# A change to a kernel

A Trainium2 kernel in Tile for eight cores. Each change is traced through the code before it is run; then its result is given, and at the end why.

## The kernel

This version passes the check below. Lines that stand in the diff are not repeated here, as marked.

~~~python
import numpy as np
import ml_dtypes
import concourse.bass as bass
from concourse import mybir
AF = mybir.ActivationFunctionType
OP = mybir.AluOpType
AX = mybir.AxisListType
BF = mybir.dt.bfloat16
F32 = mybir.dt.float32
F16 = mybir.dt.float16
I16 = mybir.dt.int16
N_CORES = 8
GROUPS = [list(range(N_CORES))]
SHARD = ("core_a", "core_b", "hbm")
L, H, I, NS, LK = 1024, 256, 704, 64, 128
HC = H // N_CORES
IC = I // N_CORES
MAGIC = 1.5 * 2.0**32
FP_ONE = 2.0**14
def input_shard_spec():
    return {
        "L0_attn_u": (SHARD, None, None),
        "L0_attn_D": (SHARD,),
        "L0_attn_log_dt": (SHARD,),
        "L0_attn_W_re": (SHARD, None),
        "L0_attn_W_im": (SHARD, None),
        "L0_ffn_w_gate": (SHARD, None),
        "L0_ffn_w_up": (SHARD, None),
        "L0_ffn_w_down": (SHARD, None),
    }
def _constants():
# ... lines 32 to 43 stand in the diff
    out = outs[0]
    ident_np, kr_np, halves_np = _constants()
    ident_d = nc.inline_tensor(ident_np, name="cident")
    kr_d = nc.inline_tensor(kr_np, name="ckr")
    halves_d = nc.inline_tensor(halves_np, name="chalves")
    groups = [(0, 2), (2, 2), (4, 2), (6, 1), (7, 1)]
    NG = len(groups)
# ... lines 51 to 58 stand in the diff
        wd_all = keep.tile([128, 6, 8, HC], BF, name="wd_all")
        xa = keep.tile([128, 8, 8, HC], BF, name="xa")
        s_all = keep.tile([128, 8, 8, HC], BF, name="s_all")
# ... lines 62 to 75 stand in the diff
        nc.sync.dma_start(out=wgu[:, 1, :], in_=ins["L0_ffn_w_up"][:, :])
        xin = ins["L0_attn_u"][0].rearrange("(j p) c -> p j c", p=128)
        S.dma_start(out=x[:, 0:4, :], in_=xin[:, 0:4, :])
        S.dma_start(out=x[:, 4:8, :], in_=xin[:, 4:8, :])
        nc.sync.dma_start(out=idj[:], in_=ident_d[:, :])
# ... lines 81 to 91 stand in the diff
        G.dma_start(out=dd[:, :], in_=ins["L0_attn_D"][:].unsqueeze(0))
        m23 = 1.5 * 2.0**23
        m23c = keep.tile([128, 1], F32, name="m23c")
        V.memset(m23c[:], m23)
        zero = keep.tile([HC, 128], BF, name="zero")
        V.memset(zero[:], 0.0)
        e0 = keep.tile([1, 8], BF, name="e0")
        V.memset(e0[:], 0.0)
        V.memset(e0[:, 0:1], 1.0)
        dpad = keep.tile([1, HC, 16], BF, name="dpad")
        V.memset(dpad[:], 0.0)
        wdT = keep.tile([128, 3, 2, HC], BF, name="wdT")
        V.memset(wdT[:], 0.0)
        hq = [keep.tile([128, 2, 736], BF, name=f"hq{i}") for i in range(2)]
        for i in range(2):
            V.memset(hq[i][:, :, I:736], 0.0)
        for t in (0, 2):
            nc.sync.dma_start(out=kp[:, 128 * t : 128 * t + 128], in_=zero[:])
        pat = "p (b k e) -> p b k e"
        with tc.collective(
            replica_groups=GROUPS,
# ... lines 113 to 119 stand in the diff
                r1 = work.tile([128, nb], F32, name=f"r1{tag}")
                rs = work.tile([128, nb, 2], BF, name=f"rs{tag}")
                t16 = work.tile([128, n], F16, name=f"t16{tag}")
                V.tensor_reduce(
# ... lines 124 to 244 stand in the diff
                        pr[:, i, :], lhsT=flip, rhs=xn[:, j : j + 2, :].rearrange("p a b -> p (a b)"),
                        start=True, stop=True,
# ... lines 247 to 384 stand in the diff
                )
                cc.wait_inc(cc.sems[4 + g], inc, acquire=[every[g][:]])
                for t in range(n):
                    j = j0 + t
                    nc.sync.dma_start(
# ... lines 390 to 413 stand in the diff
~~~

## The check

Each version is built for the chip and then run in the instruction-level simulator with its race detector on. The run must end, and the outputs must be finite and agree with the reference within bounds. A version can fail by a data race, a semaphore race, a deadlock, NaN or inf, wrong values, a read of memory that it has not written, or a refusal by the build. The simulator fills memory that was never written with NaN and refuses most reads of bytes that still belong to an earlier tile. Tile gives a tile its slot at its first write; tiles of one tag take their slots in the order in which the code first writes them, while other ready work may be reordered; a deadlock over slots is found when the kernel is built. The race detector takes semaphore waits and drains, with what follows from them, as order. Queue order serves between TensorE's matmuls and transposes, except in the row-tile case below; on another engine it does not order a compute instruction's write after an earlier compute instruction's read, whatever the distance. It also counts as data races, when nothing orders them, two engines on one PSUM bank and 32-partition quadrant, reads included; two matmuls from different row tiles of one tiling mode into one bank and quadrant; and two Pool instructions in which different Q7 cores both read or both write the same 16 partitions, the cores being counted from each operand's start partition. A wait on an engine's compute instruction covers its earlier compute instructions. Most reads of SBUF or PSUM bytes last written under another tensor's name are refused, padding included.

## Change 1, to the kernel above

~~~diff
--- before.py
+++ after.py
@@ -32,12 +32,14 @@
     ident = np.concatenate([np.eye(128), np.eye(128)[::-1]], axis=1).astype(ml_dtypes.bfloat16)
     mul = np.concatenate([np.arange(16), 16 * np.arange(8), 16 * np.arange(8)])
     ph = np.array([[0.25] * 24 + [0.5] * 8, [0.0] * 16 + [0.5] * 8 + [0.75] * 8])
-    kr = np.zeros((HC + 2, HC, 32), np.float32)
-    kr[np.arange(HC), np.arange(HC)] = mul
-    kr[HC], kr[HC + 1] = ph[0], ph[1]
-    halves = np.zeros((2, 128), np.float32)
-    halves[0, :64], halves[1, 64:] = 1.0, 1.0
-    return ident, kr.reshape(HC + 2, -1), halves
+    kr = np.zeros((3 * HC + 2, HC, 32))
+    for i in range(3):
+        kr[HC * i + np.arange(HC), np.arange(HC)] = mul
+    kr[3 * HC], kr[3 * HC + 1] = ph[0], ph[1]
+    halves = np.zeros((2, 2, 128))
+    halves[0, 0, :64], halves[1, 0, 64:] = 1.0, 1.0
+    bf = ml_dtypes.bfloat16
+    return ident, kr.reshape(3 * HC + 2, -1).astype(bf), halves.reshape(2, -1).astype(bf)
 def kernel(tc, ins, outs):
     nc = tc.nc
     V, S, T, G = nc.vector, nc.scalar, nc.tensor, nc.gpsimd
@@ -51,8 +53,7 @@
     with (
         tc.sbuf_pool(name="keep", bufs=1) as keep,
         tc.sbuf_pool(name="work", bufs=2) as work,
-        tc.psum_pool(name="psa", bufs=2) as psa,
-        tc.psum_pool(name="psb", bufs=1) as psb,
+        tc.psum_pool(name="ps", bufs=2) as ps,
         tc.tile_pool(name="dram", bufs=1, space=bass.MemoryType.DRAM) as dram,
     ):
         wgu_all = keep.tile([128, 4, 8, IC], BF, name="wgu_all")
@@ -62,14 +63,14 @@
         every = [keep.tile([128, 8, n * H], BF, name=f"every{g}") for g, (_, n) in enumerate(groups)]
         kp = dram.tile([HC, 384], BF, name="kp")
         idj = keep.tile([128, 256], BF, name="idj")
-        kr = keep.tile([HC + 2, HC * 32], F32, name="kr")
-        kl = keep.tile([HC + 2, 128], F32, name="kl")
+        kr = keep.tile([3 * HC + 2, HC * 32], BF, name="kr")
+        kl = keep.tile([3 * HC + 2, 2, 128], BF, name="kl")
         x = keep.tile([128, 8, H], BF, name="x")
         wgu = keep.tile([IC, 2, H], BF, name="wgu")
         wd = keep.tile([2 * HC, 352], BF, name="wd")
         wri = keep.tile([HC, 2, 2, NS], BF, name="wri")
-        ldt = keep.tile([HC, 1], BF, name="ldt")
-        lam = keep.tile([HC, 2, 2, NS], BF, name="lam")
+        ldt = keep.tile([3 * HC, 1], BF, name="ldt")
+        lam = keep.tile([3 * HC, 2, 2, NS], BF, name="lam")
         dd = keep.tile([1, HC], BF, name="dd")
         S.preload_act_table_set("natural_log_exp_and_others")
         nc.sync.dma_start(out=wgu[:, 0, :], in_=ins["L0_ffn_w_gate"][:, :])
@@ -81,11 +82,12 @@
         ident, flip = idj[:, 0:128], idj[:, 128:256]
         nc.sync.dma_start(out=wd[:, :], in_=ins["L0_ffn_w_down"][:, :].rearrange("r (h k) -> (r h) k", h=2))
         nc.sync.dma_start(out=kr[:], in_=kr_d[:, :])
-        G.dma_start(out=ldt[:, :], in_=ins["L0_attn_log_dt"][:].unsqueeze(1))
+        for i in range(3):
+            G.dma_start(out=ldt[HC * i : HC * i + HC, :], in_=ins["L0_attn_log_dt"][:].unsqueeze(1))
         for i, nm in enumerate(("L0_attn_Lambda_re", "L0_attn_Lambda_im")):
-            src = ins[nm][:].unsqueeze(0).unsqueeze(0).to_broadcast([HC, 2, NS])
-            G.dma_start(out=lam[:, i], in_=src)
-        G.dma_start(out=kl[HC : HC + 2, :], in_=halves_d[:, :])
+            src = ins[nm][:].unsqueeze(0).unsqueeze(0).to_broadcast([3 * HC, 2, NS])
+            S.dma_start(out=lam[:, i], in_=src)
+        G.dma_start(out=kl[3 * HC :].rearrange("p a b -> p (a b)"), in_=halves_d[:, :])
         for d in range(2):
             G.dma_start(out=wri[:, 0, d, :], in_=ins["L0_attn_W_re"][:, :])
             G.dma_start(out=wri[:, 1, d, :], in_=ins["L0_attn_W_im"][:, :])
@@ -113,7 +115,7 @@
             shared_outs=[wgu_all[:], wd_all[:], xa[:], s_all[:]] + [e[:] for e in every],
             sems=4 + NG,
         ) as cc:
-            def codes(src, p, n, tag):
+            def codes(src, p, n, tag, dsts):
                 nb = n // 16
                 am = work.tile([128, nb], F32, name=f"am{tag}")
                 sc = work.tile([128, nb, 2], BF, name=f"sc{tag}")
@@ -124,121 +126,110 @@
                     am[:p], src.rearrange("p (b j) -> p b j", j=16), axis=AX.X, op=OP.max,
                     apply_absolute_value=True,
                 )
+                yield
                 V.tensor_scalar(
                     sc[:p], am[:p].unsqueeze(2).to_broadcast([p, nb, 2]),
                     FP_ONE / 6.0, FP_ONE * 1e-12, OP.mult, OP.max,
                 )
+                yield
                 V.reciprocal(r1[:p], sc[:p, :, 0])
+                yield
                 V.tensor_copy(rs[:p], r1[:p].unsqueeze(2).to_broadcast([p, nb, 2]))
+                yield
                 V.tensor_tensor(
                     t16[:p].rearrange(pat, k=8, e=2), src.rearrange(pat, k=8, e=2),
                     rs[:p].unsqueeze(2).to_broadcast([p, nb, 8, 2]), OP.mult,
                 )
+                yield
                 ti = t16[:p].bitcast(I16)
                 V.tensor_scalar(ti, ti, MAGIC, MAGIC, OP.add, OP.subtract)
-                return t16, sc
-            def scaled(dst, t16, sc, p):
-                nb = sc.shape[1]
-                V.tensor_tensor(
-                    dst.rearrange(pat, k=8, e=2), t16.rearrange(pat, k=8, e=2),
-                    sc.unsqueeze(2).to_broadcast([p, nb, 8, 2]), OP.mult,
-                )
+                yield
+                m = n // len(dsts)
+                for i, dst in enumerate(dsts):
+                    V.tensor_tensor(
+                        dst.rearrange(pat, k=8, e=2),
+                        t16[:p, i * m : (i + 1) * m].rearrange(pat, k=8, e=2),
+                        sc[:p, i * m // 16 : (i + 1) * m // 16].unsqueeze(2).to_broadcast(
+                            [p, m // 16, 8, 2]
+                        ),
+                        OP.mult,
+                    )
+                    yield
+            def weave(steps, fill):
+                fill = list(fill)
+                for _ in steps:
+                    if fill:
+                        fill.pop(0)()
+                for f in fill:
+                    f()
             wguq = keep.tile([IC, 2 * H], BF, name="wguq")
-            t16, sc = codes(wgu[:].rearrange("p a b -> p (a b)"), IC, 2 * H, "w1")
-            scaled(wguq[:], t16[:IC], sc[:IC], IC)
             wguT = keep.tile([128, 4, IC], BF, name="wguT")
-            pt = psb.tile([128, 4, IC], BF, name="tp")
-            for kt in range(2):
-                for gu in range(2):
-                    T.transpose(
-                        pt[:, 2 * kt + gu, :],
-                        wguq[:, gu * H + kt * 128 : gu * H + kt * 128 + 128],
-                        ident[:IC, :IC],
-                    )
-            S.copy(wguT[:], pt[:])
-            inc0 = cc.remote_dma_broadcast_einops(
-                wgu_all[:], wguT[:], remote_sem=cc.sems[0], repeat="R p a m -> S p a R m"
-            )
-            cc.wait_inc(cc.sems[0], inc0, acquire=[wgu_all[:]])
+            wdq = keep.tile([2 * HC, 352], BF, name="wdq")
             st = keep.tile([128, 8, 6], F32, name="st")
             ag = keep.tile([128, 8, 2], F32, name="ag")
             rstd = keep.tile([128, 8], F32, name="rstd")
             nmr = keep.tile([128, 8], F32, name="nmr")
             xn = keep.tile([128, 8, H], BF, name="xn")
             xs = keep.tile([128, 8, 8, HC], BF, name="xs")
-            for q in range(2):
-                js = range(4 * q, 4 * q + 4)
-                jq = slice(4 * q, 4 * q + 4)
-                for j in js:
-                    V.bn_stats(st[:, j, :], x[:, j, :])
-                for j in js:
-                    V.bn_aggr(ag[:, j, :], st[:, j, :])
-                V.tensor_scalar(rstd[:, jq], ag[:, jq, 1], 1e-5, None, OP.add)
-                S.activation(rstd[:, jq], rstd[:, jq], AF.Ln)
-                S.activation(rstd[:, jq], rstd[:, jq], AF.Exp, scale=-0.5)
-                V.scalar_tensor_tensor(
-                    nmr[:, jq], ag[:, jq, 0], -1.0, rstd[:, jq], OP.mult, OP.mult
-                )
-                for j in js:
-                    S.activation(
-                        xn[:, j, :], x[:, j, :], AF.Identity,
-                        bias=nmr[:, j : j + 1], scale=rstd[:, j : j + 1],
-                    )
-            NK = HC * 32
-            dt = keep.tile([HC, 1], F32, name="dt")
-            nl = keep.tile([HC, 128], F32, name="nl")
-            lamf = lam[:].rearrange("p i a b -> p i (a b)")
-            S.activation(dt[:], ldt[:], AF.Exp)
-            S.activation(nl[:], lamf[:, 0, :], AF.Exp)
-            G.tensor_scalar(kl[:HC, :], lamf[:, 1, :], 1.0 / (2 * np.pi), dt[:, 0:1], OP.mult, OP.mult)
-            G.tensor_scalar(nl[:], nl[:], dt[:, 0:1], None, OP.mult)
-            pth = psa.tile([128, 3, 512], F32, name="big")
-            pdc = psa.tile([128, 3, 512], F32, name="big")
-            for q in range(2):
-                cq = slice(512 * q, 512 * q + 512)
-                T.matmul(pth[:, q, :], lhsT=kl[:], rhs=kr[:, cq], start=True, stop=True)
-                T.matmul(pdc[:, q, :], lhsT=nl[:], rhs=kr[:HC, cq], start=True, stop=True)
+            xq = keep.tile([128, 8, H], BF, name="xq")
+            xqT = keep.tile([128, 2, 8, 128], BF, name="xqT")
+            dt = keep.tile([3 * HC, 1], F32, name="dt")
+            kv = keep.tile([3 * HC, 2, 128], F32, name="kv")
+            kres = keep.tile([3 * HC, 2, 128], F32, name="kres")
             mag = keep.tile([128, 2, 512], F16, name="mag")
             rnd = keep.tile([128, 2, 512], F32, name="rnd")
             rr = keep.tile([128, 2, 512], F32, name="rr")
             sn = keep.tile([128, 2, 512], F16, name="sn")
-            S.activation(rnd[:], pth[:, 0:2, :], AF.Identity, bias=m23c[:, 0:1])
-            S.activation(mag[:], pdc[:, 0:2, :], AF.Exp, scale=-1.0)
-            V.scalar_tensor_tensor(rr[:], rnd[:], m23, pth[:, 0:2, :], OP.subtract, OP.subtract)
-            S.preload_act_table_set("silu_and_others")
-            S.activation(sn[:], rr[:], AF.Sin, scale=-6.2831845)
-            wdq = keep.tile([2 * HC, 352], BF, name="wdq")
-            t16, sc = codes(wd[:], 2 * HC, 352, "w2")
-            scaled(wdq[:], t16[: 2 * HC], sc[: 2 * HC], 2 * HC)
-            pt2 = psb.tile([128, 3, 2 * HC], BF, name="ob")
-            for c, w in enumerate((128, 128, 96)):
-                T.transpose(pt2[:w, c, :], wdq[:, 128 * c : 128 * c + w], ident[: 2 * HC, : 2 * HC])
-            for c0, c1, w in ((0, 2, 128), (2, 3, 96)):
-                S.copy(
-                    wdT[:w, c0:c1], pt2[:w, c0:c1].rearrange("p c (r h) -> p c h r", h=2)
-                )
-            inc1 = cc.remote_dma_broadcast_einops(
-                wd_all[:], wdT[:].rearrange("p c h r -> p (c h) r"),
-                remote_sem=cc.sems[1], repeat="R p a m -> S p a R m",
-            )
-            xq = keep.tile([128, 8, H], BF, name="xq")
-            xqT = keep.tile([128, 2, 8, 128], BF, name="xqT")
-            for g in range(2):
-                t16, sc = codes(
-                    xn[:, 4 * g : 4 * g + 4, :].rearrange("p a b -> p (a b)"), 128, 4 * H, "x"
-                )
-                scaled(
-                    xq[:, 4 * g : 4 * g + 4, :].rearrange("p a b -> p (a b)"), t16[:], sc[:], 128
-                )
-                px = psb.tile([128, 2, 4, 128], BF, name="tp")
+            z = keep.tile([128, HC, 32], BF, name="z")
+            v12 = keep.tile([128, HC, 2, 8], BF, name="v12")
+            vv = keep.tile([128, HC, 8], BF, name="vv")
+            taps = keep.tile([8, HC, 16], BF, name="taps")
+            toep = keep.tile([128, HC, 256], BF, name="toep")
+            sa = keep.tile([128, 8, 8, HC], BF, name="sa")
+            def stat(j):
+                return lambda: V.bn_stats(st[:, j, :], x[:, j, :])
+            def aggr(q):
+                def f():
+                    for j in range(4 * q, 4 * q + 4):
+                        V.bn_aggr(ag[:, j, :], st[:, j, :])
+                return f
+            def ln_scale(q):
+                jq = slice(4 * q, 4 * q + 4)
+                def f():
+                    V.tensor_scalar(rstd[:, jq], ag[:, jq, 1], 1e-5, None, OP.add)
+                    S.activation(rstd[:, jq], rstd[:, jq], AF.Ln)
+                    S.activation(rstd[:, jq], rstd[:, jq], AF.Exp, scale=-0.5)
+                return f
+            def ln_shift(q):
+                jq = slice(4 * q, 4 * q + 4)
+                return lambda: V.scalar_tensor_tensor(
+                    nmr[:, jq], ag[:, jq, 0], -1.0, rstd[:, jq], OP.mult, OP.mult
+                )
+            def norm_dve(j):
+                V.tensor_scalar(
+                    xn[:, j, :], x[:, j, :], ag[:, j, 0:1], rstd[:, j : j + 1], OP.subtract, OP.mult
+                )
+            def norm_act(j):
+                S.activation(
+                    xn[:, j, :], x[:, j, :], AF.Identity,
+                    bias=nmr[:, j : j + 1], scale=rstd[:, j : j + 1],
+                )
+            def x_codes(g):
+                gj = slice(4 * g, 4 * g + 4)
+                return codes(
+                    xn[:, gj, :].rearrange("p a b -> p (a b)"), 128, 4 * H, "x",
+                    [xq[:, gj, :].rearrange("p a b -> p (a b)")],
+                )
+            def x_transpose(g):
+                px = ps.tile([128, 2, 4, 128], BF, name="tp")
                 for j in range(4):
                     for kt in range(2):
                         T.transpose(
-                            px[:, kt, j, :], xq[:, 4 * g + j, 128 * kt : 128 * kt + 128], ident[:]
+                            px[:, kt, j, :], xq[:, 4 * g + j, 128 * kt : 128 * kt + 128], ident
                         )
-                S.copy(xqT[:, :, 4 * g : 4 * g + 4, :], px[:])
-            for q in range(2):
-                pr = psa.tile([128, 3, 512], F32, name="big")
+                return lambda: S.copy(xqT[:, :, 4 * g : 4 * g + 4, :], px[:])
+            def x_flip(q):
+                pr = ps.tile([128, 2, 512], F32, name="big")
                 for i in range(2):
                     j = 4 * q + 2 * i
                     T.matmul(
@@ -247,138 +238,76 @@
                     )
                 S.copy(
                     xs[:, :, 4 * q : 4 * q + 4, :].rearrange("p s j c -> p j s c"),
-                    pr[:, 0:2, :].rearrange("p a b -> p (a b)").rearrange(
-                        "p (j s c) -> p j s c", j=4, s=8
-                    ),
-                )
-            inc2 = cc.remote_dma_broadcast_einops(
-                xa[:].rearrange("p r j c -> p r (j c)"), xs[:].rearrange("p s j c -> p s (j c)"),
-                remote_sem=cc.sems[2], rearrange="R P S F -> S P R F",
-            )
-            cc.wait_inc(cc.sems[1], inc1, acquire=[wd_all[:]])
-            cc.wait_inc(cc.sems[2], inc2, acquire=[xa[:]])
-            z = keep.tile([128, HC, 32], BF, name="z")
-            V.tensor_tensor(
-                z[:].rearrange("p h m -> p (h m)"), mag[:].rearrange("p a b -> p (a b)"),
-                sn[:].rearrange("p a b -> p (a b)"), OP.mult,
-            )
-            pw = psb.tile([128, 2, HC], BF, name="ob")
-            for q in range(2):
-                T.transpose(
-                    pw[:, q, :], wri[:, q].rearrange("p a b -> p (a b)"), ident[:HC, :HC]
-                )
-            v12 = keep.tile([128, HC, 2, 8], BF, name="v12")
-            vv = keep.tile([128, HC, 8], BF, name="vv")
-            V.tensor_tensor(
-                v12[:], z[:, :, 16:32].rearrange("p h (q a) -> p h q a", q=2),
-                pw[:].rearrange("p q h -> p h q").unsqueeze(3).to_broadcast([128, HC, 2, 8]), OP.mult,
-            )
-            V.tensor_tensor(vv[:], v12[:, :, 0, :], v12[:, :, 1, :], OP.add)
-            G.tensor_copy(dpad[:, :, 0], dd[:])
-            pk = psb.tile([8, HC, 16], F32, name="ob")
-            T.matmul(
-                pk[:].rearrange("p h b -> p (h b)"), lhsT=e0[:],
-                rhs=dpad[:].rearrange("p h b -> p (h b)"), start=True, stop=False,
-            )
-            for h in range(HC):
-                T.matmul(
-                    pk[:, h, :], lhsT=vv[:, h, :], rhs=z[:, h, 0:16], start=False, stop=h == HC - 1
-                )
-            taps = keep.tile([8, HC, 16], BF, name="taps")
-            S.copy(taps[:], pk[:])
-            kpv = kp[:]
-            nc.sync.dma_start(
-                out=kpv.rearrange("h (t a b) -> t a h b", t=3, a=8)[1], in_=taps[:]
-            )
-            toep = keep.tile([128, HC, 256], BF, name="toep")
-            for i in range(2):
-                nc.sync.dma_start(
-                    out=toep[:, 16 * i : 16 * i + 16, :],
-                    in_=bass.AP(
-                        kpv.tensor, kpv.offset + 16 * i * 384 + 1, [[1, 128], [384, 16], [1, 256]]
-                    ),
-                )
-            sa = keep.tile([128, 8, 8, HC], BF, name="sa")
-            def convolve():
-                for i in range(2):
-                    pc = psa.tile([128, 3, 512], F32, name="big")
-                    pcf = pc[:].rearrange("p a b -> p (a b)")[:, 0:1024]
-                    pcv = pcf.rearrange("p (h b j) -> p h b j", h=16, b=8)
-                    for hh in range(16):
-                        h = 16 * i + hh
-                        T.matmul(
-                            pcv[:, hh], lhsT=toep[:, h, 0:128], rhs=xa[:, :, :, h],
-                            start=True, stop=False,
-                        )
-                        T.matmul(
-                            pcv[:, hh, :, 1:8], lhsT=toep[:, h, 128:256], rhs=xa[:, :, 0:7, h],
-                            start=False, stop=True,
-                        )
-                    S.copy(
-                        sa[:, :, :, 16 * i : 16 * i + 16].rearrange("p b j h -> p (b j) h"),
-                        pcf.rearrange("p (h f) -> p f h", h=16),
-                    )
-                inc = cc.remote_dma_broadcast_einops(
-                    s_all[:].rearrange("p r j c -> p r (j c)"),
-                    sa[:].rearrange("p s j c -> p s (j c)"),
-                    remote_sem=cc.sems[3], rearrange="R P S F -> S P R F",
-                )
-                cc.wait_inc(cc.sems[3], inc, acquire=[s_all[:]])
-            hs, pos = {}, {}
-            def stage_a(g):
+                    pr[:].rearrange("p a b -> p (a b)").rearrange("p (j s c) -> p j s c", j=4, s=8),
+                )
+            hs, pos, gts, gtu = {}, {}, {}, {}
+            def stage_a(g, t):
                 j0, n = groups[g]
-                hh = hs[g] = work.tile([128, 2, I], BF, name="hh")
-                for t in range(n):
-                    pg = psa.tile([128, 3, 512], F32, name="big")
+                for half, name in ((0, "sg"), (1, "up")):
+                    pg = ps.tile([128, 2, 512], F32, name="big")
                     pgf = pg[:].rearrange("p a b -> p (a b)")
                     for kt in range(2):
-                        wv = wgu_all[:, 2 * kt : 2 * kt + 2].rearrange("p a r m -> p (a r m)")
-                        for c0, c1 in ((0, 512), (512, 1024), (1024, 1408)):
+                        wv = wgu_all[:, 2 * kt + half].rearrange("p r m -> p (r m)")
+                        for c0, c1 in ((0, 512), (512, I)):
                             T.matmul(
                                 pgf[:, c0:c1], lhsT=xqT[:, kt, j0 + t, :], rhs=wv[:, c0:c1],
                                 start=kt == 0, stop=kt == 1,
                             )
-                    sg = work.tile([128, I], BF, name="sg")
-                    up = work.tile([128, I], BF, name="up")
-                    S.activation(sg[:], pgf[:, 0:I], AF.Silu)
-                    S.copy(up[:], pgf[:, I : 2 * I])
-                    V.tensor_tensor(hh[:, t, :], sg[:], up[:], OP.mult)
+                    dst = work.tile([128, I], BF, name=name)
+                    if half == 0:
+                        S.activation(dst[:], pgf[:, 0:I], AF.Silu)
+                        gts[g, t] = dst
+                    else:
+                        S.copy(dst[:], pgf[:, 0:I])
+                        gtu[g, t] = dst
+            def hprod(g, t):
+                def f():
+                    if g not in hs:
+                        hs[g] = keep.tile([128, groups[g][1], I], BF, name=f"hh{g}")
+                    V.tensor_tensor(hs[g][:, t, :], gts[g, t][:], gtu[g, t][:], OP.mult)
+                return f
             def stage_b(g):
                 n = groups[g][1]
-                t16, sc = codes(
-                    hs[g][:].rearrange("p a b -> p (a b)")[:, 0 : n * I], 128, n * I, f"h{n}"
-                )
-                for t in range(n):
-                    scaled(
-                        hq[g % 2][:, t, 0:I], t16[:, t * I : (t + 1) * I],
-                        sc[:, 44 * t : 44 * t + 44], 128,
-                    )
+                return codes(
+                    hs[g][:].rearrange("p a b -> p (a b)")[:, 0 : n * I], 128, n * I, f"h{n}",
+                    [hq[g % 2][:, t, 0:I] for t in range(n)],
+                )
             def stage_c(g):
                 n = groups[g][1]
-                po = pos[g] = psb.tile([128, 2, H], F32, name="ob")
+                po = pos[g] = ps.tile([128, 2, H], F32, name="ob")
+                hTs = []
                 for t in range(n):
-                    ph = psb.tile([128, 6, 128], BF, name="tp")
+                    ph = ps.tile([128, 6, 128], BF, name="tp")
                     for c in range(6):
                         k0 = 352 * (c % 2) + 128 * (c // 2)
                         T.transpose(ph[:, c, :], hq[g % 2][:, t, k0 : k0 + 128], ident)
                     hT = work.tile([128, 6, 128], BF, name="hT")
                     S.copy(hT[:], ph[:])
+                    hTs.append(hT)
+                for t in range(n):
                     for c in range(6):
                         T.matmul(
-                            po[:, t, :], lhsT=hT[:, c, :],
+                            po[:, t, :], lhsT=hTs[t][:, c, :],
                             rhs=wd_all[:, c].rearrange("p r m -> p (r m)"),
                             start=c == 0, stop=c == 5,
                         )
+                gs = pos[g] = keep.tile([128, n, H], BF, name=f"gs{g}")
+                S.activation(gs[:], po[:, 0:n], AF.Silu)
             def stage_d(g):
                 j0, n = groups[g]
-                gs = work.tile([128, n, H], BF, name=f"gs{n}")
-                S.activation(gs[:], pos[g][:, 0:n], AF.Silu)
-                ob = work.tile([128, n, H], BF, name=f"obuf{n}")
+                gs = pos[g]
+                ob = keep.tile([128, n, H], BF, name=f"ob{g}")
                 gv = gs[:].rearrange("p j (r c) -> p j r c", r=8)
-                V.tensor_tensor(
-                    gv, gv, s_all[:, :, j0 : j0 + n, :].rearrange("p r j c -> p j r c"), OP.mult
-                )
-                V.tensor_tensor(ob[:], gs[:], x[:, j0 : j0 + n, :], OP.add)
+                def mul():
+                    V.tensor_tensor(
+                        gv, gv, s_all[:, :, j0 : j0 + n, :].rearrange("p r j c -> p j r c"), OP.mult
+                    )
+                def add():
+                    V.tensor_tensor(ob[:], gs[:], x[:, j0 : j0 + n, :], OP.add)
+                    send(g, ob)
+                return [mul, add]
+            def send(g, ob):
+                j0, n = groups[g]
                 inc = cc.remote_dma_broadcast_einops(
                     every[g][:], ob[:].rearrange("p a b -> p (a b)"),
                     remote_sem=cc.sems[4 + g], repeat="R p f -> S p R f",
@@ -390,24 +319,180 @@
                         out=out[:, 128 * j : 128 * j + 128, :].rearrange("r p c -> p r c"),
                         in_=every[g][:, :, t * H : (t + 1) * H],
                     )
-            stage_a(0)
-            stage_b(0)
-            stage_a(1)
-            stage_c(0)
-            convolve()
-            stage_b(1)
-            stage_a(2)
-            stage_c(1)
-            stage_d(0)
-            stage_b(2)
-            stage_a(3)
-            stage_c(2)
-            stage_d(1)
-            stage_b(3)
-            stage_a(4)
-            stage_c(3)
-            stage_d(2)
-            stage_b(4)
-            stage_c(4)
-            stage_d(3)
-            stage_d(4)
+            def convolve(i):
+                pc = ps.tile([128, 2, 512], F32, name="big")
+                pcf = pc[:].rearrange("p a b -> p (a b)")
+                pcv = pcf.rearrange("p (h b j) -> p h b j", h=16, b=8)
+                for hh in range(16):
+                    h = 16 * i + hh
+                    T.matmul(
+                        pcv[:, hh], lhsT=toep[:, h, 0:128], rhs=xa[:, :, :, h], start=True, stop=False
+                    )
+                    T.matmul(
+                        pcv[:, hh, :, 1:8], lhsT=toep[:, h, 128:256], rhs=xa[:, :, 0:7, h],
+                        start=False, stop=True,
+                    )
+                S.copy(
+                    sa[:, :, :, 16 * i : 16 * i + 16].rearrange("p b j h -> p (b j) h"),
+                    pcf.rearrange("p (h f) -> p f h", h=16),
+                )
+            ET = mybir.EngineType
+            order = tc.manual_schedule(engines={ET.PE, ET.Activation, ET.DVE, ET.Pool})
+            with order:
+                lamf = lam[:].rearrange("p i a b -> p i (a b)")
+                S.activation(dt[:], ldt[:], AF.Exp)
+                S.activation(kv[:, 1, :], lamf[:, 0, :], AF.Exp)
+                G.tensor_scalar(
+                    kv[:, 0, :], lamf[:, 1, :], 1.0 / (2 * np.pi), dt[:, 0:1], OP.mult, OP.mult
+                )
+                G.tensor_scalar(kv[:, 1, :], kv[:, 1, :], dt[:, 0:1], None, OP.mult)
+                G.tensor_copy(kl[: 3 * HC], kv[:])
+                G.tensor_tensor(kres[:], kv[:], kl[: 3 * HC], OP.subtract)
+                for i in (1, 2):
+                    G.tensor_copy(kl[HC * i : HC * i + HC], kres[HC * i : HC * i + HC])
+                G.tensor_tensor(kres[2 * HC :], kres[2 * HC :], kl[2 * HC : 3 * HC], OP.subtract)
+                G.tensor_copy(kl[2 * HC : 3 * HC], kres[2 * HC :])
+                G.tensor_copy(dpad[:, :, 0], dd[:])
+                weave(
+                    codes(wgu[:].rearrange("p a b -> p (a b)"), IC, 2 * H, "w1", [wguq[:]]),
+                    [stat(0), stat(1), stat(2), stat(3), aggr(0), ln_scale(0)],
+                )
+                pt = ps.tile([128, 4, IC], BF, name="tp")
+                for kt in range(2):
+                    for gu in range(2):
+                        T.transpose(
+                            pt[:, 2 * kt + gu, :],
+                            wguq[:, gu * H + kt * 128 : gu * H + kt * 128 + 128],
+                            ident[:IC, :IC],
+                        )
+                S.copy(wguT[:], pt[:])
+                inc0 = cc.remote_dma_broadcast_einops(
+                    wgu_all[:], wguT[:], remote_sem=cc.sems[0], repeat="R p a m -> S p a R m"
+                )
+                cc.wait_inc(cc.sems[0], inc0, acquire=[wgu_all[:]])
+                stat(4)()
+                stat(5)()
+                ln_shift(0)()
+                norm_dve(0)
+                norm_dve(1)
+                norm_act(2)
+                norm_act(3)
+                stat(6)()
+                stat(7)()
+                aggr(1)()
+                ln_scale(1)()
+                pth = ps.tile([128, 2, 512], F32, name="big")
+                pdc = ps.tile([128, 2, 512], F32, name="big")
+                for q in range(2):
+                    T.matmul(
+                        pth[:, q, :], lhsT=kl[:, 0, :], rhs=kr[:, 512 * q : 512 * q + 512],
+                        start=True, stop=True,
+                    )
+                for q in range(2):
+                    T.matmul(
+                        pdc[:, q, :], lhsT=kl[:, 1, :], rhs=kr[:, 512 * q : 512 * q + 512],
+                        start=True, stop=True,
+                    )
+                pw = ps.tile([128, 2, HC], BF, name="ob")
+                for q in range(2):
+                    T.transpose(
+                        pw[:, q, :], wri[:, q].rearrange("p a b -> p (a b)"), ident[:HC, :HC]
+                    )
+                S.activation(rnd[:], pth[:], AF.Identity, bias=m23c[:, 0:1])
+                S.activation(mag[:], pdc[:], AF.Exp, scale=-1.0)
+                w2 = codes(wd[:], 2 * HC, 352, "w2", [wdq[:]])
+                step2 = lambda: next(w2, None)
+                weave(x_codes(0), [step2] * 4 + [ln_shift(1)] + [step2] * 3)
+                for _ in w2:
+                    pass
+                for j in range(4, 8):
+                    norm_act(j)
+                S.preload_act_table_set("silu_and_others")
+                x_transpose(0)()
+                pt2 = ps.tile([128, 3, 2 * HC], BF, name="ob")
+                for c, w in enumerate((128, 128, 96)):
+                    T.transpose(
+                        pt2[:w, c, :], wdq[:, 128 * c : 128 * c + w], ident[: 2 * HC, : 2 * HC]
+                    )
+                for c0, c1, w in ((0, 2, 128), (2, 3, 96)):
+                    S.copy(wdT[:w, c0:c1], pt2[:w, c0:c1].rearrange("p c (r h) -> p c h r", h=2))
+                inc1 = cc.remote_dma_broadcast_einops(
+                    wd_all[:], wdT[:].rearrange("p c h r -> p (c h) r"),
+                    remote_sem=cc.sems[1], repeat="R p a m -> S p a R m",
+                )
+                V.scalar_tensor_tensor(rr[:], rnd[:], m23, pth[:], OP.subtract, OP.subtract)
+                S.activation(sn[:], rr[:], AF.Sin, scale=-6.2831845)
+                stage_a(0, 0)
+                x_flip(0)
+                stage_a(0, 1)
+                x_flip(1)
+                inc2 = cc.remote_dma_broadcast_einops(
+                    xa[:].rearrange("p r j c -> p r (j c)"), xs[:].rearrange("p s j c -> p s (j c)"),
+                    remote_sem=cc.sems[2], rearrange="R P S F -> S P R F",
+                )
+                cc.wait_inc(cc.sems[1], inc1, acquire=[wd_all[:]])
+                cc.wait_inc(cc.sems[2], inc2, acquire=[xa[:]])
+                def tap0():
+                    V.tensor_tensor(
+                        z[:].rearrange("p h m -> p (h m)"), mag[:].rearrange("p a b -> p (a b)"),
+                        sn[:].rearrange("p a b -> p (a b)"), OP.mult,
+                    )
+                def tap1():
+                    V.tensor_tensor(
+                        v12[:], z[:, :, 16:32].rearrange("p h (q a) -> p h q a", q=2),
+                        pw[:].rearrange("p q h -> p h q").unsqueeze(3).to_broadcast([128, HC, 2, 8]),
+                        OP.mult,
+                    )
+                def tap2():
+                    V.tensor_tensor(vv[:], v12[:, :, 0, :], v12[:, :, 1, :], OP.add)
+                weave(x_codes(1), [tap0, lambda: None, tap1, tap2, hprod(0, 0), lambda: None, hprod(0, 1)])
+                pk = ps.tile([8, HC, 16], F32, name="ob")
+                T.matmul(
+                    pk[:].rearrange("p h b -> p (h b)"), lhsT=e0[:],
+                    rhs=dpad[:].rearrange("p h b -> p (h b)"), start=True, stop=False,
+                )
+                for h in range(HC):
+                    T.matmul(
+                        pk[:, h, :], lhsT=vv[:, h, :], rhs=z[:, h, 0:16],
+                        start=False, stop=h == HC - 1,
+                    )
+                S.copy(taps[:], pk[:])
+                kpv = kp[:]
+                nc.sync.dma_start(
+                    out=kpv.rearrange("h (t a b) -> t a h b", t=3, a=8)[1], in_=taps[:]
+                )
+                for i in range(2):
+                    nc.sync.dma_start(
+                        out=toep[:, 16 * i : 16 * i + 16, :],
+                        in_=bass.AP(
+                            kpv.tensor, kpv.offset + 16 * i * 384 + 1,
+                            [[1, 128], [384, 16], [1, 256]],
+                        ),
+                    )
+                stage_a(1, 0)
+                x_transpose(1)()
+                stage_a(1, 1)
+                weave(stage_b(0), [lambda: None, lambda: None, hprod(1, 0), lambda: None, hprod(1, 1)])
+                stage_a(2, 0)
+                stage_c(0)
+                stage_a(2, 1)
+                weave(stage_b(1), [hprod(2, 0), lambda: None, hprod(2, 1)])
+                convolve(0)
+                stage_a(3, 0)
+                convolve(1)
+                inc3 = cc.remote_dma_broadcast_einops(
+                    s_all[:].rearrange("p r j c -> p r (j c)"),
+                    sa[:].rearrange("p s j c -> p s (j c)"),
+                    remote_sem=cc.sems[3], rearrange="R P S F -> S P R F",
+                )
+                cc.wait_inc(cc.sems[3], inc3, acquire=[s_all[:]])
+                stage_c(1)
+                stage_a(4, 0)
+                weave(stage_b(2), [hprod(3, 0), hprod(4, 0)] + stage_d(0))
+                stage_c(2)
+                weave(stage_b(3), [lambda: None] + stage_d(1))
+                stage_c(3)
+                weave(stage_b(4), [lambda: None, lambda: None] + stage_d(2))
+                stage_c(4)
+                for f in stage_d(3) + stage_d(4):
+                    f()
~~~

### Trace

1. Hunks in order.
- `_constants`: `kr` becomes (98, 32, 32) bf16, `halves` (2, 256) bf16.
- Pools: `psa`/`psb` become one `ps`, bufs=2, with tags tp, big, ob.
- Tiles: `kr`, `kl`, `ldt`, `lam` grow to 96 or 98 partitions; `kr` and `kl` become BF.
- Loads: three `ldt` DMAs; the `lam` DMAs move to `S`; `halves` goes to `kl[96:98]`.
- `codes` becomes a generator with `dsts`; `weave` is added; LayerNorm and taps become helper functions.
- `stage_a(g, t)` uses two "big" tiles; `hh{g}`, `gs{g}`, `ob{g}` move to `keep`.
- A `manual_schedule` body fixes the order on PE, Activation, DVE and Pool.

2. PSUM space. tp: the largest tile is `px`, 2·4·128·2 = 2048 B, one bank, two slots. big: `[128, 2, 512]` F32 is two banks, two slots, four banks. ob: `pk` is 32·16·4 = 2048 B and `po` 2·256·4 = 2048 B, one bank, two slots. The total is 2+4+2 = 8, exactly the eight banks. SBUF growth is a few KiB on a kernel with room left (`hh` 11264 B against 5632 B before).

3. Do the constants match the new matmul? `kl[:, 0, :]` is [98,128] and `kr[:, 512q:512q+512]` is [98,512]. Rows 32i+h carry `mul` in column block h, i = 0..2. `mul` holds integers up to 15 and multiples of 16 up to 112, exact in bf16; phases 0.25, 0.5 and 0.75 are exact. Row 96 of `kl` is one over columns 0–63 of half 0, row 97 over 64–127; half 1 is zero, so `pdc` gets no phase. All 98 rows are written: 0–95 by Pool, 96–97 by the DMA.

4. Does the bf16 split restore the F32 value? `G.tensor_copy(kl[: 3 * HC], kv[:])` puts hi in all three blocks. `kres = kv - kl` is the residue everywhere. The loop over i=1,2 writes mid into blocks 1 and 2. Then block 2 of `kres` loses mid and its bf16 goes to block 2. Blocks hold hi, mid, lo: about 24 bits. Products with `mul` accumulate in F32, so the phase keeps its accuracy.

5. Pool cores: can operands starting at partition 32 or 64 collide with full-width ones? The full `tensor_tensor` serves partitions 32–47 with core 2, while the copy of `kl[32:64]` serves them with core 0. The Trainium skill (GPSIMD) says consecutive Pool instructions are no barrier between cores and asks for a semaphore wait. The copy reads `kres`, which the subtraction wrote, a RAW dependence that Tile tracks and for which it generates the semaphore; that wait covers the earlier Pool instructions as well. The i=2 copy follows that wait. The last subtraction and copy both start at 64, on the same cores. `dpad` is partition 0, core 0. No unordered pair is left.

6. Loads. `lam[:, i]` is [96,2,64] from a broadcast source. It moves from `G` to `S`, a hardware queue, which cannot cast. Is Lambda BF? The drawing of the input is not printed in full. Some other inputs go without casting into BF tiles on `nc.sync` (`w_gate`, `w_up`, `w_down`) and `S` (`u`), and all parameter tiles are BF, so BF is the consistent reading. This stays a small residual risk.

7. `codes` yields six times, then once per `dst`. For `x_codes(0)` there are 7 yields and 8 fills: four `step2`, `ln_shift(1)`, three `step2`. Seven `next` calls emit all seven parts of w2, so `wdq` is complete before the pt2 transposes. Scale slices: `i * m // 16` with m=704 gives 0 and 44, as before.

8. `big` slots in order. `pth`, `pdc`, then `stage_a(0, 0)` takes slot 0 after `V.scalar_tensor_tensor(rr[:], ...)`, which the code places ahead of it, and slot 1 after `mag`. Later tiles are each evacuated by an `S` instruction issued right after their matmuls. Matmul groups per bank: columns 0–511 and 512–703 lie in different banks, each with its own `start=kt == 0`.

9. `ob` slots: `pw` (0), `pt2` (1), `pk` (1) after the wdT copies; `po0` (0) after `tap1` reads `pw`, in the weave before `pk`, `po1` (1) after `taps`. Then `po2` waits for the `gs` activation of group 0, inside `stage_c(0)`. In `stage_c`, t=1's start clears the shared bank's bits only after t=0's six matmuls ended, so the sum of t=0 stands.

10. `sg`/`up`, two slots each. `stage_a(1, 0)` needs `hprod(0,0)`, emitted in the `x_codes(1)` weave before it. `stage_a(2, 0)` needs `hprod(1,0)`, in the stage_b(0) weave before it. `stage_a(3, 0)` needs `hprod(2,0)`, in the stage_b(1) weave; `stage_a(4, 0)` needs `hprod(2,1)`, same weave. Each release is earlier in program order, so a fixed order makes no cycle.

11. Are Python names ready? `stage_b(g)` evaluates `hs[g]` at the call: `hs[1]` is created in the stage_b(0) weave, `hs[2]` in stage_b(1)'s, `hs[3]` and `hs[4]` in stage_b(2)'s. `stage_d(g)` reads `pos[g]`, rebound to `gs` by `stage_c(g)`, which always comes earlier: stage_c(0), (1), (2) precede the weaves with stage_d(0), (1), (2).

12. Data before use across engines. `stage_a(1, 1)` uses j=3 from `x_transpose(0)`; `stage_a(2, 0)` uses j=4, after `x_transpose(1)`. `x_flip(1)` needs xn 4–7, issued on `S` before the silu preload. `stage_d(0)` needs `s_all`: `inc3` follows `convolve(1)`, whose `S.copy` precedes. `convolve` needs `toep` from `taps`, which is copied before. `hq[0]` is rewritten by stage_b(2) after `stage_c(0)`.

13. Activation tables: Ln and Exp (`dt`, `kv`, both `ln_scale`, `mag`) all come before `preload_act_table_set("silu_and_others")`; Sin and Silu come after. No function falls on the wrong side.

14. Operands. `rr` has one PSUM input (`pth`), `tap1` one (`pw`); Pool operands are all SBUF; paired SBUF inputs in the split start in equal quadrants. Accumulating matmuls into `pk` use K=1 then K=128, as the old block did. If collective sends sit on Pool, their order is the same on every core: inc0, wait0, inc1, inc2, wait1, wait2, inc3, wait3, then the groups. Each wait has its sends before it, so peers do not block each other.

15. Weighing. No fault followed from the printed lines. The riskiest new access is Pool's partial-partition rewriting of `kl`, closed by the RAW on `kres` through `G.tensor_copy(kl[HC * i : HC * i + HC], kres[HC * i : HC * i + HC])`. Residual doubts are Lambda's dtype on the `S` queue and the builder's handling of `manual_schedule`. The forecast is a pass.

Verdict before the run: it passes the check (chance of passing: 77 in 100).

### Result

The version passed the check.

## Why change 1 passed

A near version deadlocked:

~~~text
concourse.bass_interp.DeadlockException: Deadlock detected!
Tile hh_675 (needed by I-676, InstTensorTensor from kernel.py::267) is waiting for a slot of tag 'hh' (without tag= or offset=, a tile's tag is its name) of pool 'work' (bufs=2); all of that tag's slots are held by hh_524, hh_672.
If the tiles on a line above must be live at the same time, raise bufs= for their tag or give some of them another tag.
Core 0, ins I-677, InstReciprocal from kernel.py::135 deadlocked waiting for instruction I-676, InstTensorTensor from kernel.py::267 to start in instruction I-677
[cut]
~~~

From that version to this one:

~~~diff
--- before.py
+++ after.py
@@ -264,5 +264,5 @@
                 def f():
                     if g not in hs:
-                        hs[g] = work.tile([128, 2, I], BF, name="hh")
+                        hs[g] = keep.tile([128, groups[g][1], I], BF, name=f"hh{g}")
                     V.tensor_tensor(hs[g][:, t, :], gts[g, t][:], gtu[g, t][:], OP.mult)
                 return f
~~~

What the near version breaks is the lifetime of the `hh` tiles under a fixed order. In `weave(stage_b(1), [hprod(2, 0), lambda: None, hprod(2, 1)])` the fill `hprod(2, 0)` runs after the first yield of `codes`. It writes `hs[2]` for the first time, and so asks for a slot, while `stage_b(1)` has still to read `hs[1]` as `src` in its `t16` multiply. Two slots would still serve there, because `stage_b(0)`, the only reader of `hs[0]`, comes earlier in the order. The passing line, `hs[g] = keep.tile([128, groups[g][1], I], BF, name=f"hh{g}")`, gives every group its own tag, so no first write waits for a release.

The near version differs in that line alone: tag `hh` in `work`, bufs=2. Its message says a third `hh` tile, needed by an `InstTensorTensor` at I-676, found both slots held, and that the `InstReciprocal` I-677 on core 0 waits for I-676 to start. A first write of an `hh` tile comes directly before a reciprocal only in the later weave `weave(stage_b(2), [hprod(3, 0), hprod(4, 0)] + stage_d(0))`: `hs[2]` is still to be read, `hprod(3, 0)` takes the other slot, and `hprod(4, 0)` asks for a third just before `codes` issues its reciprocal. The multiply that would release `hs[2]` comes after that reciprocal in the fixed order, so the wait never ends. The rule comes from the message and from Tile's slot allocation at first write.

On a chip. No chip run of this version is shown, and a pass in the simulator leaves that open.

The trace in hindsight. The forecast was right, but the real risk was not tested: step 2 noted the `hh` tiles only as SBUF growth, and step 11 only asked whether `hs[g]` exists as a name. Step 10 examined slots for `sg`/`up` and left `hh` out.

Step 2's "`hh` 11264 B against 5632 B before" can be recounted: the old `[128, 2, I]` BF tile takes 2·704·2 = 2816 B, two slots 5632 B; the new tiles hold 8·704·2 = 11264 B, so its figures stand.

Step 7 stands as well: 4+1+3 is 8 fills, and `weave` runs the eighth fill afterwards, so seven `next` calls do finish w2.

The pass settles step 6's doubt on the `lam` load and step 15's on `manual_schedule`.

To carry over. When a Tile kernel is moved to a fixed engine order with interleaved stages, count the live tiles of each shared tag at every first write, and check that the read that frees a slot comes earlier in that order.
